# Single-pass float32r counting matmuls for the expert ranking, with the constant matrices staged through the first-layer activation buffer

A Trainium2 kernel in raw Bass, reviewed for correctness before it was run.

## The reference

~~~python
import numpy as np
import jax
import jax.numpy as jnp
def _softmax(x, axis=-1):
    return jax.nn.softmax(x, axis=axis)
def _gelu(x):
    return jax.nn.gelu(x, approximate=True)
def _silu(x):
    return jax.nn.silu(x)
def _sigmoid(x):
    return jax.nn.sigmoid(x)
def _layernorm(x, axis=-1, eps=1e-05):
    m = jnp.mean(x, axis=axis, keepdims=True)
    v = jnp.var(x, axis=axis, keepdims=True)
    return (x - m) / jnp.sqrt(v + eps)
def _scatter_add(tgt, idx, src, axis=0):
    return tgt.at[idx].add(src)
def _segment_sum(src, seg, n):
    return jax.ops.segment_sum(src, seg, n)
kernel_name = 'mk_seq_postln_d1_jaxref_r8_bedf1a'
def setup_inputs(seed: int=0):
    np.random.seed(seed)
    _w = jnp.asarray
    def _L0_attn_setup():
        import jax, jax.numpy as jnp
        import numpy as np
        HIDDEN = 256
        HEADS = 8
        HEAD_DIM = HIDDEN // HEADS
        EPS = 1e-05
        def _position_thetas(head_dim, scale=10000.0):
            x = jnp.linspace(0.0, 1.0, head_dim // 2)
            thetas = 1.0 / scale ** x
            return jnp.repeat(thetas, 2)
        def _decay_gammas(num_heads):
            x = jnp.linspace(np.log(1 / 32), np.log(1 / 64), num_heads)
            return 1.0 - jnp.exp(x)
        def _decay_mask(n, s, gammas):
            qpos = jnp.arange(n, dtype=jnp.float32)[:, None]
            kpos = jnp.arange(s, dtype=jnp.float32)[None, :]
            dist = qpos - kpos
            dist = jnp.where(dist < 0, jnp.inf, dist)
            return gammas[:, None, None] ** dist[None]
        def _multiply_by_i(x):
            xe = x[..., ::2]
            xo = x[..., 1::2]
            return jnp.stack((-xo, xe), axis=-1).reshape(x.shape)
        def _theta_shift(x, sin, cos):
            return x * cos + _multiply_by_i(x) * sin
        key = jax.random.key(seed)
        ks = jax.random.split(key, 10)
        std = 0.02
        x = jax.random.normal(ks[0], (2, 512, HIDDEN), dtype=jnp.float32)
        def lin(k):
            return jax.random.normal(k, (HIDDEN, HIDDEN), dtype=jnp.float32) * std
        return {'x': x, 'w_q': lin(ks[1]), 'b_q': jnp.zeros((HIDDEN,), jnp.float32), 'w_k': lin(ks[2]), 'b_k': jnp.zeros((HIDDEN,), jnp.float32), 'w_v': lin(ks[3]), 'b_v': jnp.zeros((HIDDEN,), jnp.float32), 'w_g': lin(ks[4]), 'b_g': jnp.zeros((HIDDEN,), jnp.float32), 'w_o': lin(ks[5]), 'b_o': jnp.zeros((HIDDEN,), jnp.float32), 'gn_weight': jnp.ones((HIDDEN,), jnp.float32), 'gn_bias': jnp.zeros((HIDDEN,), jnp.float32)}
    _L0_attn_in = _L0_attn_setup()
    def _L0_ffn_setup():
        import jax, jax.numpy as jnp
        import numpy as np
        E, H, I = (8, 256, 512)
        TOP_K = 1
        B, S = (1, 256)
        key = jax.random.key(seed)
        ks = jax.random.split(key, 7)
        std = 0.02
        return {'hidden_states': jax.random.normal(ks[0], (B, S, H), dtype=jnp.float32), 'router_w': jax.random.normal(ks[1], (E, H), dtype=jnp.float32) * std, 'gate_up_proj': jax.random.normal(ks[2], (E, H, 2 * I), dtype=jnp.float32) * std, 'down_proj': jax.random.normal(ks[3], (E, I, H), dtype=jnp.float32) * std, 'shared_gate_w': jax.random.normal(ks[4], (H, I), dtype=jnp.float32) * std, 'shared_up_w': jax.random.normal(ks[5], (H, I), dtype=jnp.float32) * std, 'shared_down_w': jax.random.normal(ks[6], (I, H), dtype=jnp.float32) * std}
    _L0_ffn_in = _L0_ffn_setup()
    _d = {'L0_attn_x': _L0_attn_in['x'], 'L0_attn_w_q': _L0_attn_in['w_q'], 'L0_attn_b_q': _L0_attn_in['b_q'], 'L0_attn_w_k': _L0_attn_in['w_k'], 'L0_attn_b_k': _L0_attn_in['b_k'], 'L0_attn_w_v': _L0_attn_in['w_v'], 'L0_attn_b_v': _L0_attn_in['b_v'], 'L0_attn_w_g': _L0_attn_in['w_g'], 'L0_attn_b_g': _L0_attn_in['b_g'], 'L0_attn_w_o': _L0_attn_in['w_o'], 'L0_attn_b_o': _L0_attn_in['b_o'], 'L0_attn_gn_weight': _L0_attn_in['gn_weight'], 'L0_attn_gn_bias': _L0_attn_in['gn_bias'], 'L0_ffn_router_w': _L0_ffn_in['router_w'], 'L0_ffn_gate_up_proj': _L0_ffn_in['gate_up_proj'], 'L0_ffn_down_proj': _L0_ffn_in['down_proj'], 'L0_ffn_shared_gate_w': _L0_ffn_in['shared_gate_w'], 'L0_ffn_shared_up_w': _L0_ffn_in['shared_up_w'], 'L0_ffn_shared_down_w': _L0_ffn_in['shared_down_w']}
    _x0 = _d['L0_attn_x']
    _d['L0_attn_x'] = jax.random.normal(jax.random.fold_in(jax.random.key(seed), 1), (16, 256, 256), dtype=_x0.dtype)
    del _x0
    return _d
def reference(L0_attn_x, L0_attn_w_q, L0_attn_b_q, L0_attn_w_k, L0_attn_b_k, L0_attn_w_v, L0_attn_b_v, L0_attn_w_g, L0_attn_b_g, L0_attn_w_o, L0_attn_b_o, L0_attn_gn_weight, L0_attn_gn_bias, L0_ffn_router_w, L0_ffn_gate_up_proj, L0_ffn_down_proj, L0_ffn_shared_gate_w, L0_ffn_shared_up_w, L0_ffn_shared_down_w):
    def _L0_attn_ref(x, w_q, b_q, w_k, b_k, w_v, b_v, w_g, b_g, w_o, b_o, gn_weight, gn_bias):
        import jax, jax.numpy as jnp
        import numpy as np
        HIDDEN = 256
        HEADS = 8
        HEAD_DIM = HIDDEN // HEADS
        EPS = 1e-05
        def _position_thetas(head_dim, scale=10000.0):
            x = jnp.linspace(0.0, 1.0, head_dim // 2)
            thetas = 1.0 / scale ** x
            return jnp.repeat(thetas, 2)
        def _decay_gammas(num_heads):
            x = jnp.linspace(np.log(1 / 32), np.log(1 / 64), num_heads)
            return 1.0 - jnp.exp(x)
        def _decay_mask(n, s, gammas):
            qpos = jnp.arange(n, dtype=jnp.float32)[:, None]
            kpos = jnp.arange(s, dtype=jnp.float32)[None, :]
            dist = qpos - kpos
            dist = jnp.where(dist < 0, jnp.inf, dist)
            return gammas[:, None, None] ** dist[None]
        def _multiply_by_i(x):
            xe = x[..., ::2]
            xo = x[..., 1::2]
            return jnp.stack((-xo, xe), axis=-1).reshape(x.shape)
        def _theta_shift(x, sin, cos):
            return x * cos + _multiply_by_i(x) * sin
        B, N, _ = x.shape
        q = x @ w_q + b_q
        k = x @ w_k + b_k
        v = x @ w_v + b_v
        g = x @ w_g + b_g
        def split(t):
            return t.reshape(B, N, HEADS, HEAD_DIM).transpose(0, 2, 1, 3)
        q, k, v = (split(q), split(k), split(v))
        thetas = _position_thetas(HEAD_DIM)
        pos = jnp.arange(N, dtype=jnp.float32)[:, None] * thetas[None, :]
        sin = jnp.sin(pos)[None, None]
        cos = jnp.cos(pos)[None, None]
        q = _theta_shift(q, sin, cos)
        k = _theta_shift(k, sin, cos)
        gammas = _decay_gammas(HEADS)
        mask = _decay_mask(N, N, gammas)
        scale = HEAD_DIM ** 0.5
        sim = jnp.einsum('bhnd,bhsd->bhns', q, k / scale) * mask[None]
        ret = jnp.einsum('bhns,bhsd->bhnd', sim, v)
        ret = ret.transpose(0, 2, 1, 3).reshape(B, N, HIDDEN)
        r = ret.reshape(B, N, HEADS, HEAD_DIM)
        mean = r.mean(axis=-1, keepdims=True)
        var = r.var(axis=-1, keepdims=True)
        r = (r - mean) / jnp.sqrt(var + EPS)
        ret = r.reshape(B, N, HIDDEN) * gn_weight + gn_bias
        gate = jax.nn.silu(g) * ret
        return gate @ w_o + b_o
    def _L0_ffn_ref(hidden_states, router_w, gate_up_proj, down_proj, shared_gate_w, shared_up_w, shared_down_w):
        import jax, jax.numpy as jnp
        import numpy as np
        E, H, I = (8, 256, 512)
        TOP_K = 1
        B, S = (1, 256)
        orig_shape = hidden_states.shape
        x = hidden_states.reshape(-1, H)
        T = x.shape[0]
        logits = x @ router_w.T
        top_vals, top_idx = jax.lax.top_k(logits, TOP_K)
        scores = jnp.full_like(logits, -jnp.inf)
        scores = scores.at[jnp.arange(T)[:, None], top_idx].set(top_vals)
        scores = jax.nn.sigmoid(scores.astype(jnp.float32)).astype(logits.dtype)
        xr = x[None, :, :] * scores.T[:, :, None]
        gate_up = jnp.einsum('eth,ehf->etf', xr, gate_up_proj)
        gate, up = jnp.split(gate_up, 2, axis=-1)
        routed = jnp.einsum('etf,efh->eth', up * jax.nn.silu(gate), down_proj)
        routed_sum = routed.sum(axis=0)
        shared = jax.nn.silu(x @ shared_gate_w) * (x @ shared_up_w) @ shared_down_w
        return (shared + routed_sum).reshape(orig_shape)
    x = L0_attn_x
    x = _layernorm(x + _L0_attn_ref(x, L0_attn_w_q, L0_attn_b_q, L0_attn_w_k, L0_attn_b_k, L0_attn_w_v, L0_attn_b_v, L0_attn_w_g, L0_attn_b_g, L0_attn_w_o, L0_attn_b_o, L0_attn_gn_weight, L0_attn_gn_bias), axis=-1)
    x = _layernorm(x + _L0_ffn_ref(x, L0_ffn_router_w, L0_ffn_gate_up_proj, L0_ffn_down_proj, L0_ffn_shared_gate_w, L0_ffn_shared_up_w, L0_ffn_shared_down_w), axis=-1)
    return x
_drawn_inputs = setup_inputs
def setup_inputs(seed=0):
    import zlib
    import numpy as np
    out = dict(_drawn_inputs(seed))
    spreads = {'L0_attn_b_q': (0.0, 0.409),
     'L0_attn_b_k': (0.0, 0.1),
     'L0_attn_b_v': (0.0, 0.1),
     'L0_attn_b_g': (0.0, 0.441),
     'L0_attn_b_o': (0.0, 0.1),
     'L0_attn_gn_weight': (1.0, 0.6),
     'L0_attn_gn_bias': (0.0, 0.8)}
    factors = {'L0_ffn_router_w': 6.642,
     'L0_ffn_gate_up_proj': 6.261,
     'L0_ffn_down_proj': 6.254,
     'L0_ffn_shared_gate_w': 8.0,
     'L0_ffn_shared_up_w': 8.0,
     'L0_ffn_shared_down_w': 8.0}
    for name, (base, spread) in spreads.items():
        noise = np.random.default_rng([zlib.crc32(name.encode()), seed]).standard_normal(out[name].shape)
        drawn = base * np.exp(spread * noise) if base else spread * noise
        out[name] = jnp.asarray(drawn.astype(out[name].dtype))
    for name, factor in factors.items():
        out[name] = (out[name] * factor).astype(out[name].dtype)
    return out
~~~

## The kernel before

This version passed the check below.

Parts that the change does not touch are left out, as marked.

~~~python
from contextlib import ExitStack
import numpy as np
import concourse.bass as bass
from concourse import mybir
F32 = mybir.dt.float32
F32R = mybir.dt.float32r
I32 = mybir.dt.int32
ALU = mybir.AluOpType
ACT = mybir.ActivationFunctionType
X = mybir.AxisListType.X
P = 128
SEQS, SEQ, D = 16, 256, 256
HEADS = 8
HD = D // HEADS
HALF = HD // 2
PAIRS = SEQS // 2
TOK = 2 * SEQ
TILES = TOK // P
NTILE = SEQS * SEQ // P
KT = D // P
EXPERTS, FF = 8, 512
FT = FF // P
SLOTS = NTILE + EXPERTS - 1
TOKENS = SEQS * SEQ
EARLY = NTILE - TILES - (EXPERTS - 1)
ROWS = 5
BLANKS = 7
OUTS = 4
TURNS = 8
SEATS = (EXPERTS - 1) * TOKENS + SLOTS * P
SEAT = 3
EPS = 1e-5
N_IN = 8
ROUTE = 13
PASSES = ((0, 0), (0, 1), (1, 0))
def build(nc, x, w_q, b_q, w_k, b_k, w_v, b_v, w_g, b_g, w_o, b_o, gn_w, gn_b, router_w,
          gate_up, down, sh_gate, sh_up, sh_down, x_t, rotation, squares, token_seats, free_seats, out):
    ctx = ExitStack()
    with ctx:
        def scratch(name, shape, dt=F32):
            return nc.dram_tensor(name, shape, dt, kind="Internal").ap()
        def f32(ap):
            return ap.bitcast(F32)
        def tensors(stack):
            return lambda name, shape, dt=F32: stack.enter_context(nc.sbuf_tensor(name, shape, dt))
        xz_d = scratch("xz_d", [TOKENS + 1, 2 * D])
        seat_d = scratch("seat_d", [SEATS, SEAT], I32)
        sb = tensors(ctx)
        ident = sb("ident", [P, P])
        causal = sb("causal", [P, P])
        before = sb("before", [P, P])
        ones = sb("ones", [P, P])
        priority = sb("priority", [P, EXPERTS])
        slot_no = sb("slot_no", [P, SLOTS])
        warm = sb("warm", [P, 1])
        minus_half = sb("minus_half", [P, TILES * HEADS])
        bias_qk = sb("bias_qk", [P, 2, 2])
        bias_v = sb("bias_v", [P, D])
        bias_g = sb("bias_g", [P, KT])
        bias_o = sb("bias_o", [P, D])
        norm_w = sb("norm_w", [P, KT])
        norm_b = sb("norm_b", [P, KT])
        wr = sb("wr", [P, KT, 2, EXPERTS], F32R)
        raw_r = sb("raw_r", [P, KT, EXPERTS])
        mean_v = sb("mean_v", [P, KT, HEADS])
        mean_b = sb("mean_b", [P, HEADS])
        wo = sb("wo", [P, KT, D])
# ... lines 68 to 77 left out
        early_end = sb("early_end", [P, EXPERTS])
        early_n = sb("early_n", [P, EXPERTS])
        passed = sb("passed", [P, EARLY, EXPERTS - 1])
        skipped = sb("skipped", [P, EARLY, EXPERTS - 1])
        slot_e = sb("slot_e", [P, SLOTS])
        slot_ei = sb("slot_ei", [P, SLOTS], I32)
        slot_r = sb("slot_r", [P, SLOTS])
        slot_row = sb("slot_row", [P, SLOTS])
        slot_ri = sb("slot_ri", [P, SLOTS], I32)
        rest = sb("rest", [P, 2 * TOK - 2 * EARLY * (EXPERTS - 1) - 5 * SLOTS - 8 * EXPERTS])
        seats = sb("seats", [P, NTILE, SEAT], I32)
        stage = sb("stage", [P, TILES, SEAT], I32)
        place_i = sb("place_i", [P, TILES], I32)
        logits = sb("logits", [P, TILES, EXPERTS])
        top = sb("top", [P, TILES])
        hot = sb("hot", [P, TILES, EXPERTS])
        ranked = sb("ranked", [P, TILES, EXPERTS])
        first_of = sb("first_of", [P, TILES])
        start = sb("start", [P, TILES + 1, EXPERTS])
        spot = sb("spot", [P, TILES, EXPERTS])
        place = sb("place", [P, TILES])
        minus_one = sb("minus_one", [P, TILES])
        inv_e = sb("inv_e", [P, TILES])
        powed = sb("powed", [P, TILES])
        powed1 = sb("powed1", [P, TILES])
        zero = sb("zero", [P, EXPERTS])
        region = sb("region", [P, EXPERTS])
        seat = sb("seat", [P, SLOTS, SEAT], I32)
        x1T = sb("x1T", [P, 2, KT, TOK], F32R)
        x1 = sb("x1", [P, TILES, D])
        places = ExitStack()
        with places:
# ... lines 110 to 177 left out
        duo = [ctx.enter_context(nc.psum_tensor(f"duo{i}", [P, 2, 512], F32)) for i in range(4)]
# ... lines 179 to 198 left out
        def new(name):
            return ctx.enter_context(nc.semaphore(name))
        class sig:
# ... lines 202 to 205 left out
            c_in = new("c_in")
            r_in = new("r_in")
            wqk_in = new("wqk_in")
            wv_in = new("wv_in")
# ... lines 210 to 262 left out
            h_top = new("h_top")
            h_rest = new("h_rest")
            wsd_hi = new("wsd_hi")
            wsd_lo = new("wsd_lo")
            lgT_ps = new("lgT_ps")
            lgT_ok = new("lgT_ok")
            lg_ps = new("lg_ps")
            lg_ok = new("lg_ok")
            dn_ps = new("dn_ps")
            zs_ok = new("zs_ok")
            zs_out = new("zs_out")
            zero_ok = new("zero_ok")
            zrow_out = new("zrow_out")
            free_out = new("free_out")
            route = new("route")
            hot_ok = new("hot_ok")
            rank_ps = new("rank_ps")
            place_ok = new("place_ok")
            pow_ok = new("pow_ok")
            pow1_ok = new("pow1_ok")
            score_ok = new("score_ok")
            ids_ok = new("ids_ok")
            scat = new("scat")
            plan = new("plan")
            plan_ok = new("plan_ok")
            egu_in = [new(f"egu_in{e}") for e in range(EXPERTS)]
            edn_in = new("edn_in")
            ew_hi = new("ew_hi")
            ew_lo = new("ew_lo")
            ew_lo2 = new("ew_lo2")
            xsT_ps = new("xsT_ps")
# ... lines 294 to 314 left out
        def x1_of(p):
            return x1_last if p == PAIRS - 1 else x1
        def in_parts(a):
            return 1 <= a < PAIRS - 1
# ... lines 319 to 332 left out
        def spread(vector, n=D):
            return bass.AP(vector.tensor, 0, [[0, P], [1, n]])
        def over(ap, n):
            return bass.AP(ap.tensor, ap.offset, [list(ap.ap[0]), [0, n], *[list(a) for a in ap.ap[1:]]])
        def each(ap, n):
# ... lines 338 to 340 left out
        def _(sp):
# ... lines 342 to 354 left out
            sp.wait_ge(sig.xT_lo, KT)
            sp.dma_start(x_in[:, :, :], x_t[1].rearrange("p (k n) -> p k n", k=KT)).then_inc(sig.xin, 16)
            sp.wait_ge(sig.rot_in[3], 16)
            sp.wait_ge(sig.wg_in, 16)
            sp.dma_start(raw_gu[:, 0, :, :], sh_gate.rearrange("(k p) n -> p k n", p=P)).then_inc(sig.raw_in, 16)
            sp.dma_start(raw_gu[:, 1, :, :], sh_up.rearrange("(k p) n -> p k n", p=P)).then_inc(sig.raw_in, 16)
            sp.dma_start(raw_r[:, :, :], router_w.rearrange("p (k e) -> p k e", k=KT)).then_inc(sig.raw_in, 16)
            sp.dma_start(ident[:, :], squares[:, 0:P]).then_inc(sig.ident_in, 16)
            sp.dma_start(causal[:, :], squares[:, P:2 * P]).then_inc(sig.ident_in, 16)
            sp.dma_start(wo[:, :, :], w_o.rearrange("(k p) n -> p k n", p=P)).then_inc(sig.c_in, 16)
            sp.dma_start(bias_o[:, :], spread(b_o)).then_inc(sig.c_in, 16)
            sp.dma_start(norm_w[:, :], gn_w.rearrange("(p k) -> p k", k=KT)).then_inc(sig.c_in, 16)
            sp.dma_start(norm_b[:, :], gn_b.rearrange("(p k) -> p k", k=KT)).then_inc(sig.c_in, 16)
            sp.dma_start(x_res[:, :, :], tile_rows(x, 0, TILES)).then_inc(sig.xres_in, 16)
            sp.dma_start(wsd[:, :, :], sh_down.rearrange("(k p) n -> p k n", p=P)).then_inc(sig.r_in, 16)
            sp.dma_start(before[:, :], squares[:, 2 * P:3 * P]).then_inc(sig.r_in, 16)
            sp.dma_start(ones[:, :], squares[:, 3 * P:4 * P]).then_inc(sig.r_in, 16)
            sp.dma_start(priority[:, :], squares[:, 4 * P:4 * P + EXPERTS]).then_inc(sig.r_in, 16)
            sp.dma_start(slot_no[:, :], squares[:, 4 * P + EXPERTS:4 * P + EXPERTS + SLOTS]).then_inc(sig.r_in, 16)
            o = 4 * P + EXPERTS + SLOTS
            sp.dma_start(region[:, :], squares[:, o:o + EXPERTS]).then_inc(sig.r_in, 16)
            sp.dma_start(start[:, TILES, :], squares[:, o:o + EXPERTS]).then_inc(sig.r_in, 16)
            sp.dma_start(seats[:, :, :], token_seats.rearrange("p (t c) -> p t c", c=SEAT)).then_inc(sig.r_in, 16)
            sp.dma_start(seat_d, free_seats).then_inc(sig.free_out, 16)
            def gate_up_in(e):
                sp.dma_start(w_gu[:, e, :, :], gate_up[e].rearrange("(k p) n -> p k n", p=P))\
                    .then_inc(sig.egu_in[e], 16)
            gate_up_in(EXPERTS - 2)
            def step(t):
                if t and has(t + 1):
                    sp.wait_ge(sig.xT_lo, KT * (t + 1))
                    sp.dma_start(x_in[:, :, :], x_t[t + 1].rearrange("p (k n) -> p k n", k=KT)).then_inc(sig.xin, 16)
# ... lines 387 to 439 left out
        def _(act):
# ... lines 441 to 448 left out
            def x_hi(t):
                for k in range(KT):
                    act.wait_ge(sig.xin, 16 * (t + 1))
                    if t > 1:
                        act.wait_ge(sig.g_ps, KT * (t if t > 2 else t - 1))
                        act.wait_ge(sig.qk_ps, 4 * (t if t > 2 else t - 1))
                    nc.scalar.activation(xT_of(t)[:, 0, k, :], x_in[:, k, :], ACT.Copy).then_inc(sig.xT_hi, 1)
            x_hi(0)
            act.wait_ge(sig.wqk_in, 16 * 2)
            for g in range(2):
                cols = slice(P * g, P * (g + 1))
                nc.scalar.activation(wqk[:, :, 0, :, cols], raw_qk[:, :, :, cols], ACT.Copy).then_inc(sig.w_hi, 1)
            act.wait_ge(sig.center, 4)
            nc.scalar.activation(wvg[:, 0, :, 0:D], raw_vg[:, :, 0:D], ACT.Copy).then_inc(sig.w_hi, 1)
            act.wait_ge(sig.wg_in, 16)
            nc.scalar.activation(wvg[:, 0, :, D:2 * D], raw_vg[:, :, D:2 * D], ACT.Copy).then_inc(sig.w_hi, 1)
            def off_diagonal(a, j):
                act.wait_ge(sig.s_ps, 8 * a + j + 1)
                act.wait_ge(sig.av_ps, at(4 * a + j // 2 - 1))
                nc.scalar.activation(sims[:, j % 4, :, 1, :], sim_duo(a, j)[:, :, P:2 * P], ACT.Copy)\
                    .then_inc(sig.s_off, 1)
            def ret_copy(a, g):
                act.wait_ge(sig.av_ps, 4 * a + 2 * g + 2)
                act.wait_ge(sig.var_ok, 2 * a)
                nc.scalar.activation(retT[:, g, :], duo[2][:, g, :], ACT.Copy).then_inc(sig.retT_ok, 1)
            def squared(a):
                for i in range(2):
# ... lines 476 to 478 left out
            def x1_hi(f):
                for k in range(KT):
# ... lines 481 to 483 left out
                    if f == 0:
                        act.wait_ge(sig.g_ps, KT * 2)
                        act.wait_ge(sig.qk_ps, 4 * 2)
                    nc.scalar.activation(x1T[:, 0, k, :], x1T_duo(f)[:, k, :], ACT.Copy).then_inc(sig.x1T_hi, 1)
            def gate_act(t, parts=range(KT)):
                for k in parts:
# ... lines 490 to 494 left out
            def logits_copy(f):
                act.wait_ge(sig.lgT_ps, f + 1)
                act.wait_ge(sig.lg_ps, f)
                nc.scalar.activation(lgT[:, :], x1_duo(f)[0:2 * EXPERTS, 0, :], ACT.Copy).then_inc(sig.lgT_ok, 1)
            def shared_act(f, j):
                act.wait_ge(sig.gu_ps, 2 * FT * f + 2 * j + 1)
# ... lines 501 to 503 left out
            def h_high(f, j):
                if h_parts(f):
                    act.wait_ge(sig.h_ok, FT * f + j + 1)
                    act.wait_ge(sig.dn_ps, 2 * f)
                    nc.scalar.activation(hT_hi[:, j, :], s_act[:, j % 2, :], ACT.Copy).then_inc(sig.h_top, 1)
            def y_scaled(a):
                for k in range(KT):
                    act.wait_ge(sig.c_in, 16 * 4)
                    act.wait_ge(sig.yT_ps, a + 1)
                    act.wait_ge(sig.o_ps, 2 * a)
                    nc.scalar.activation(yT[:, k, :], duo[3][:, k, :], ACT.Identity, bias=norm_b[:, k:k + 1],
                                         scale=norm_w[:, k:k + 1]).then_inc(sig.yT_n, 1)
            def y_top(a):
                for k in range(KT):
                    act.wait_ge(sig.yT_ok, KT * a + k + 1)
                    nc.scalar.activation(yT_hi[:, k, :], yT[:, k, :], ACT.Copy).then_inc(sig.yT_top, 1)
            def first_norm(f):
                act.wait_ge(sig.nmr_ok, f + 1)
                if x1_of(f) is x1:
                    act.wait_ge(sig.x1_out, 16 * f)
                    act.wait_ge(sig.x1T_ps, KT * f)
                    act.wait_ge(sig.zs_ok, 2 * f)
                for q in range(TILES):
                    nc.scalar.activation(x1_of(f)[:, q, :], x_res[:, q, :], ACT.Identity, bias=nmr[:, q:q + 1],
                                         scale=ln_r[:, q:q + 1]).then_inc(sig.x1_ok, 1)
            def expert_hi(e):
                act.wait_ge(sig.egu_in[e], 16)
                if e < 2:
                    act.wait_ge(sig.g_ps, KT * PAIRS)
                    act.wait_ge(sig.xT_lo, KT * PAIRS)
                elif e < 4:
                    act.wait_ge(sig.av_ps, 4 * PAIRS)
                elif e == 4:
                    act.wait_ge(sig.var_ok, 2 * PAIRS)
                elif e == 5:
                    act.wait_ge(sig.o_ps, 2 * PAIRS)
                elif e == 7:
                    act.wait_ge(sig.o_ps, 2 * (PAIRS - 1))
                nc.scalar.activation(w_gu_hi[:, e, :, :], w_gu[:, e, :, :], ACT.Copy).then_inc(sig.ew_hi, 1)
            def later_weights_hi():
                act.wait_ge(sig.raw_in, 16 * 3)
                nc.scalar.activation(wsgu[:, :, 0, :, :], raw_gu[:, :, :, :], ACT.Copy).then_inc(sig.w_hi, 1)
                nc.scalar.activation(wr[:, :, 0, :], raw_r[:, :, :], ACT.Copy).then_inc(sig.w_hi, 1)
                act.wait_ge(sig.c_in, 16 * 4)
                act.wait_ge(sig.w_lo, 4)
                nc.scalar.activation(wo_s[:, 0, :, :], wo[:, :, :], ACT.Copy).then_inc(sig.w_hi, 1)
            x_hi(1)
            gate_act(0)
            for t in range(1, PAIRS + 2):
# ... lines 553 to 605 left out
                    h_high(f, 2)
                    if t == PAIRS:
                        expert_hi(3)
                    shared_act(f, 3)
                    h_high(f, 3)
                    if t == PAIRS:
                        expert_hi(4)
                if has(a) and t < PAIRS:
                    y_scaled(a)
                    if in_parts(a):
                        y_top(a)
                    if t == 3:
                        expert_hi(EXPERTS - 2)
                    if t == 1:
                        act.wait_ge(sig.r_in, 16 * N_IN)
                        act.wait_ge(sig.w_lo, 4)
                        nc.scalar.activation(wsd_s[:, 0, :, :], wsd[:, :, :], ACT.Copy).then_inc(sig.wsd_hi, 1)
            act.wait_ge(sig.gu_ps, 2 * FT * PAIRS)
            for e in range(4):
                act.dma_start(w_dn[:, e, :, :], down[e].rearrange("(k p) n -> p k n", p=P)).then_inc(sig.edn_in, 16)
            def rows_hi(s):
                if is_slot(s):
                    act.wait_ge(sig.xsT_ps, at(s + 1))
                    act.wait_ge(sig.eg_ps, at(2 * s))
                    nc.scalar.activation(xsT[:, 0, :, :], duo[3][:, 0, 0:D].rearrange("p (k n) -> p k n", k=KT),
                                         ACT.Copy).then_inc(sig.xsT_hi, 1)
            rows_hi(0)
            for s in range(SLOTS):
                act.wait_ge(sig.eg_ps, 2 * s + 1)
                if s:
                    act.wait_ge(sig.eh_ok, s)
# ... lines 637 to 640 left out
                if s:
                    act.wait_ge(sig.ed_ps, s)
                nc.scalar.activation(ehT[:, :, :], duo[2][:, 0, :].rearrange("p (f n) -> p f n", f=FT), ACT.Copy)\
                    .then_inc(sig.ehT_ok, 1)
        @block.gpsimd
        def _(pool):
# ... lines 647 to 671 left out
            def residual(a):
                pool.wait_ge(sig.c_in, 16 * 4)
                pool.wait_ge(sig.xres_in, 16 * (a + 1))
                nc.gpsimd.tensor_tensor(x_res[:, :, :], x_res[:, :, :], over(bias_o[:, :], TILES),
                                        ALU.add).then_inc(sig.xb_ok, 1)
            def norm_scales(f):
                pool.wait_ge(sig.mv_ok, TILES * (f + 1))
                nc.gpsimd.tensor_scalar(ln_e[:, :], mv[:, :, 1], EPS, None, ALU.add).then_inc(sig.lne_ok, 1)
                nc.gpsimd.tensor_tensor(nm[:, :], mv[:, :, 0], minus_one[:, :], ALU.mult).then_inc(sig.nm_ok, 1)
                pool.wait_ge(sig.lne_ok, f + 1)
                pool.wait_ge(sig.x1_ok, TILES * f)
# ... lines 683 to 685 left out
                pool.wait_ge(sig.lnr_ok, f + 1)
                nc.gpsimd.tensor_tensor(nmr[:, :], nm[:, :], ln_r[:, :], ALU.mult).then_inc(sig.nmr_ok, 1)
            def expert_rest(e, n):
                pool.wait_ge(sig.ew_hi, n)
                nc.gpsimd.tensor_tensor(w_gu[:, e, :, :].bitcast(F32R), w_gu[:, e, :, :], f32(w_gu_hi[:, e, :, :]),
                                        ALU.subtract).then_inc(sig.ew_lo2, 1)
            def seat_scores(p):
                pool.wait_ge(sig.scat, 16 * TILES * p)
                pool.wait_ge(sig.free_out, 16)
                pool.wait_ge(sig.r_in, 16 * N_IN)
                nc.gpsimd.tensor_copy(stage[:, :, 0:2], seats[:, TILES * p:TILES * p + TILES, 0:2])\
                    .then_inc(sig.ids_ok, 1)
                pool.wait_ge(sig.route, ROUTE * p + 2)
                nc.gpsimd.tensor_tensor(powed[:, :], inv_e[:, :], top[:, :], ALU.pow).then_inc(sig.pow_ok, 1)
                pool.wait_ge(sig.pow_ok, p + 1)
# ... lines 701 to 781 left out
        def _(dve):
# ... lines 783 to 787 left out
            def products(t, s):
# ... lines 789 to 792 left out
                if t == 0:
                    dve.wait_ge(sig.rot_in[s], 16)
                for f, to in enumerate((turned, cross)):
                    last = nc.vector.scalar_tensor_tensor(
                        out=to[:, g, side, :].rearrange("p (b n) -> p b n", b=2),
                        in0=q_k_bank(t, s).rearrange("p (b n) -> p b n", b=2),
                        scalar=bias_qk[:, side, g:g + 1],
                        in1=over(rot[:, 4 * side + 2 * g + f, :], 2), op0=ALU.add, op1=ALU.mult)
                last.then_inc(sig.prod_ok, 1)
            def swap(t, g):
# ... lines 803 to 806 left out
            def masked(a, quad):
                for j in range(2 * quad, 2 * quad + 2):
# ... lines 809 to 811 left out
                    mask = bass.AP(causal[:, :].tensor, 0, [[P, P], [0, 2], [0, 2], [1, P]])
                    nc.vector.tensor_tensor(sims[:, j % 4, :, 0::2, :], src, mask, ALU.mult).then_inc(sig.s_diag, 1)
            def v_biased(t):
                for i in range(2):
                    dve.wait_ge(sig.v_ps, 2 * t + i + 1)
                    dve.wait_ge(sig.av_ps, 4 * t)
                    nc.vector.tensor_tensor(v[:, 2 * i:2 * i + 2, :], duo[0][:, i, :].rearrange("p (q n) -> p q n", q=2),
                                            over(bias_v[:, :], 2), ALU.add).then_inc(sig.v_ok, 1)
            def x1_lo(f):
                for k in range(KT):
# ... lines 822 to 831 left out
            def group_norm(a, halves=range(2)):
                if a == 0:
                    dve.wait_ge(sig.zrow_out, 16)
                for i in halves:
                    dve.wait_ge(sig.rstd_ok, 2 * a + i + 1)
                    dve.wait_ge(sig.yT_ps, a)
                    nc.vector.tensor_tensor(
                        y[:, 2 * i:2 * i + 2, :].rearrange("p q (h d) -> p (q h) d", d=HD),
                        duo[3][:, i, :].rearrange("p (h d) -> p h d", d=HD),
                        each(rstd[:, 16 * i:16 * i + 16], HD), ALU.mult)\
                        .then_inc(sig.rn_ok, 1)
            def gated(a):
                for k in range(KT):
                    dve.wait_ge(sig.yT_n, KT * a + k + 1)
                    dve.wait_ge(sig.gate_ok, KT * a + k + 1)
                    nc.vector.tensor_tensor(yT[:, k, :], yT[:, k, :], gateT[:, a % 2, k, :], ALU.mult)\
                        .then_inc(sig.yT_ok, 1)
            def y_rest(a):
# ... lines 850 to 853 left out
            def shared_product(f, j):
# ... lines 855 to 857 left out
                to = s_act[:, j % 2, :] if h_parts(f) else hT[:, j, :]
                nc.vector.tensor_tensor(to, duo[j % 2][:, 1, :], s_act[:, j % 2, :], ALU.mult)\
                    .then_inc(sig.h_ok, 1)
            def h_low(f, j):
# ... lines 862 to 922 left out
            def plan_early():
                dve.wait_ge(sig.route, ROUTE * (PAIRS - 1))
                nc.vector.memset(zero[:, :], 0.0).then_inc(sig.plan, 1)
                counted(1, 0)
                nc.vector.tensor_tensor_scan(early_end[:, :], slots_f[:, :], zero[:, :], 0.0, ALU.add, ALU.add)\
                    .then_inc(sig.plan, 1)
                nc.vector.tensor_scalar(skip[:, :], slots_f[:, :], -float(P), float(TOKENS), ALU.mult, ALU.add)\
                    .then_inc(sig.plan, 1)
                dve.wait_ge(sig.plan, 7)
                nc.vector.tensor_tensor(passed[:, :, :], each(slot_no[:, 0:EARLY], EXPERTS - 1),
                                        over(early_end[:, 0:EXPERTS - 1], EARLY), ALU.is_ge).then_inc(sig.plan, 1)
                dve.wait_ge(sig.plan, 8)
                nc.vector.tensor_tensor(skipped[:, :, :], passed[:, :, :], over(skip[:, 0:EXPERTS - 1], EARLY), ALU.mult)\
                    .then_inc(sig.plan, 1)
                nc.vector.tensor_reduce(slot_e[:, 0:EARLY], passed[:, :, :], X, ALU.add).then_inc(sig.plan, 1)
# ... lines 938 to 940 left out
                nc.vector.scalar_tensor_tensor(out=slot_row[:, 0:EARLY], in0=slot_no[:, 0:EARLY], scalar=float(P),
                                               in1=slot_r[:, 0:EARLY], op0=ALU.mult, op1=ALU.add).then_inc(sig.plan, 1)
                nc.vector.tensor_copy(slot_ei[:, 0:EARLY], slot_e[:, 0:EARLY]).then_inc(sig.plan_ok, 1)
                dve.wait_ge(sig.plan, 12)
                nc.vector.tensor_copy(slot_ri[:, 0:EARLY], slot_row[:, 0:EARLY]).then_inc(sig.plan_ok, 1)
            def plan_counts():
                dve.wait_ge(sig.route, ROUTE * PAIRS)
                counted(12, P - 1)
                nc.vector.tensor_scalar(early_end[:, :], early_end[:, :], float(EARLY), None, ALU.min).then_inc(sig.plan, 1)
# ... lines 950 to 960 left out
            def plan_late():
                late = SLOTS - EARLY
                dve.wait_ge(sig.plan, 22)
                nc.vector.tensor_tensor(passed[:, 0:late, :], each(slot_no[:, 0:late], EXPERTS - 1),
                                        over(slot_end[:, 0:EXPERTS - 1], late), ALU.is_ge).then_inc(sig.plan, 1)
                nc.vector.tensor_scalar(skip[:, 0:EXPERTS - 1], skip[:, 0:EXPERTS - 1], float(P), float(TOKENS),
                                        ALU.mult, ALU.add).then_inc(sig.plan, 1)
                dve.wait_ge(sig.plan, 24)
                nc.vector.tensor_tensor(skipped[:, 0:late, :], passed[:, 0:late, :], over(skip[:, 0:EXPERTS - 1], late),
                                        ALU.mult).then_inc(sig.plan, 1)
                nc.vector.tensor_reduce(slot_e[:, EARLY:SLOTS], passed[:, 0:late, :], X, ALU.add).then_inc(sig.plan, 1)
                nc.vector.tensor_scalar(slot_row[:, EARLY:SLOTS], slot_no[:, 0:late], early_n[:, 0:1], float(P),
                                        ALU.add, ALU.mult).then_inc(sig.plan, 1)
                dve.wait_ge(sig.plan, 25)
                nc.vector.tensor_reduce(slot_r[:, EARLY:SLOTS], skipped[:, 0:late, :], X, ALU.add).then_inc(sig.plan, 1)
# ... lines 976 to 979 left out
                dve.wait_ge(sig.plan, 29)
                nc.vector.tensor_copy(slot_ri[:, EARLY:SLOTS], slot_row[:, EARLY:SLOTS]).then_inc(sig.plan_ok, 1)
            def choose(p):
                dve.wait_ge(sig.lg_ps, p + 1)
                dve.wait_ge(sig.r_in, 16 * N_IN)
                parts = x1_duo(p)[:, 1, 0:2 * TILES * EXPERTS].rearrange("p (q h e) -> p q h e", h=2, e=EXPERTS)
                nc.vector.tensor_reduce(logits[:, :, :], parts.rearrange("p q h e -> p q e h"), X, ALU.add)\
                    .then_inc(sig.route, 1)
                dve.wait_ge(sig.route, at(ROUTE * p + 1))
                dve.wait_ge(sig.pow_ok, at(p))
                nc.vector.tensor_reduce(top[:, :], logits[:, :, :], X, ALU.max).then_inc(sig.route, 1)
                dve.wait_ge(sig.route, at(ROUTE * p + 2))
                nc.vector.tensor_tensor(hot[:, :, :], logits[:, :, :], each(top[:, :], EXPERTS), ALU.is_equal)\
                    .then_inc(sig.route, 1)
                dve.wait_ge(sig.route, at(ROUTE * p + 3))
                nc.vector.tensor_tensor(ranked[:, :, :], hot[:, :, :], over(priority[:, :], TILES), ALU.mult)\
                    .then_inc(sig.route, 1)
                dve.wait_ge(sig.route, at(ROUTE * p + 4))
                nc.vector.tensor_reduce(first_of[:, :], ranked[:, :, :], X, ALU.max).then_inc(sig.route, 1)
                dve.wait_ge(sig.route, at(ROUTE * p + 5))
                nc.vector.tensor_tensor(hot[:, :, :], ranked[:, :, :], each(first_of[:, :], EXPERTS), ALU.is_equal)\
                    .then_inc(sig.hot_ok, 1)
            def go_on(p):
                dve.wait_ge(sig.route, at(ROUTE * p))
                nc.vector.tensor_copy(start[:, 0, :], start[:, TILES, :]).then_inc(sig.route, 1)
            def find_seats(p):
                dve.wait_ge(sig.rank_ps, at(p + 1))
                totals = x1_duo(p)[:, 1, 3 * TILES * EXPERTS:4 * TILES * EXPERTS].rearrange("p (q e) -> p q e", e=EXPERTS)
                ranks = x1_duo(p)[:, 1, 2 * TILES * EXPERTS:3 * TILES * EXPERTS].rearrange("p (q e) -> p q e", e=EXPERTS)
                for q in range(TILES):
                    dve.wait_ge(sig.route, at(ROUTE * p + 6 + q))
                    nc.vector.tensor_tensor(start[:, q + 1, :], start[:, q, :], totals[:, q, :], ALU.add)\
                        .then_inc(sig.route, 1)
                dve.wait_ge(sig.route, at(ROUTE * p + 10))
                nc.vector.tensor_tensor(spot[:, :, :], ranks, start[:, 0:TILES, :], ALU.add).then_inc(sig.route, 1)
                dve.wait_ge(sig.route, at(ROUTE * p + 11))
                dve.wait_ge(sig.hot_ok, at(p + 1))
                nc.vector.tensor_tensor(spot[:, :, :], spot[:, :, :], hot[:, :, :], ALU.mult).then_inc(sig.route, 1)
                dve.wait_ge(sig.route, at(ROUTE * p + 12))
                nc.vector.tensor_reduce(place[:, :], spot[:, :, :], X, ALU.add).then_inc(sig.route, 1)
                dve.wait_ge(sig.route, at(ROUTE * p + 13))
                dve.wait_ge(sig.scat, at(16 * TILES * p))
                nc.vector.tensor_copy(place_i[:, :], place[:, :]).then_inc(sig.place_ok, 1)
            nc.vector.memset(y[:, 0:2, :], 0.0).then_inc(sig.blank_ok, 1)
            x_lo(0)
            dve.wait_ge(sig.wqk_in, 16 * 2)
            for g in range(2):
                cols = slice(P * g, P * (g + 1))
                dve.wait_ge(sig.w_hi, g + 1)
                nc.vector.tensor_tensor(wqk[:, :, 1, :, cols], raw_qk[:, :, :, cols], f32(wqk[:, :, 0, :, cols]),
                                        ALU.subtract).then_inc(sig.w_lo, 1)
            def rest_of_vg(n, cols):
                dve.wait_ge(sig.w_hi, n)
# ... lines 1033 to 1043 left out
            for k in range(KT):
                nc.vector.scalar_tensor_tensor(out=v_heads[:, k], in0=each(mean_v[:, k, :], HD), scalar=-1.0 / HD,
                                               in1=v_heads[:, k], op0=ALU.mult, op1=ALU.add).then_inc(sig.center, 1)
            products(0, 1)
            rest_of_vg(3, slice(0, D))
            nc.vector.scalar_tensor_tensor(out=b_heads, in0=each(mean_b[:, :], HD), scalar=-1.0 / HD,
                                           in1=b_heads, op0=ALU.mult, op1=ALU.add).then_inc(sig.center, 1)
            swap(0, 0)
            rest_of_vg(4, slice(D, 2 * D))
# ... lines 1053 to 1170 left out
            def slot_act(s):
# ... lines 1172 to 1175 left out
                nc.vector.scalar_tensor_tensor(out=eh[:, :], in0=duo[s % 2][:, 1, :], scalar=f32(seat[:, s, :])[:, 2:3],
                                               in1=e_act[:, :], op0=ALU.mult, op1=ALU.mult).then_inc(sig.eh_ok, 1)
            def slot_sum(s):
                dve.wait_ge(sig.ed_ps, s + 1)
# ... lines 1180 to 1188 left out
            def slot_norm(s):
                dve.wait_ge(sig.mv2_ok, s + 1)
                dve.wait_ge(sig.lnr2_ok, s + 1)
                nc.vector.tensor_scalar(of[:, s % OUTS, :], of[:, s % OUTS, :], mv2[:, s % 2, 0:1],
                                        ln2_r[:, s % 2:s % 2 + 1], ALU.subtract, ALU.mult).then_inc(sig.of_ok, 1)
            rows_lo(0)
            shared_sum(PAIRS - 1, 1)
# ... lines 1196 to 1213 left out
        def _(pe):
            mm = nc.tensor.matmul
            def three(out_, left, right, kt, start=True, stop=True):
                for k in range(kt):
                    for n, (a, b) in enumerate(PASSES):
                        last = mm(out_, left(a, k), right(b, k), start=start and k == 0 and n == 0,
                                  stop=stop and k == kt - 1 and n == len(PASSES) - 1)
                return last
            def project(t, s):
                side, g = s % 2, s // 2
                if t == 0:
                    pe.wait_ge(sig.xT_hi, KT)
                    pe.wait_ge(sig.w_hi, g + 1)
                    for n, (a, b) in enumerate(PASSES):
                        if n == 1:
                            pe.wait_ge(sig.xT_lo, KT)
# ... lines 1230 to 1351 left out
            def router(f):
                pe.wait_ge(sig.x1T_lo, KT * (f + 1))
                if f == 0:
                    pe.wait_ge(sig.w_lo, 6)
                    pe.wait_ge(sig.r_in, 16 * N_IN)
                for k in range(KT):
                    for part in range(2):
# ... lines 1359 to 1370 left out
                            pe.wait_ge(sig.s_diag, 8 * (f + 2))
                        else:
                            pe.wait_ge(sig.h_ok, FT * f)
                    else:
                        pe.wait_ge(sig.h_ok, FT * f + j - 1)
                three(duo[j % 2][:, i, :], lambda part, k: wsgu[:, i, part, k, j * P:(j + 1) * P],
                      lambda part, k: x1T[:, part, k, :], KT).then_inc(sig.gu_ps, 1)
            def logits_transposes(f):
                pe.wait_ge(sig.lgT_ok, f + 1)
                for q in range(TILES):
                    last = nc.tensor.transpose(x1_duo(f)[:, 1, 2 * q * EXPERTS:2 * (q + 1) * EXPERTS],
                                               lgT[:, q * P:(q + 1) * P], ident[0:2 * EXPERTS, 0:2 * EXPERTS])
                last.then_inc(sig.lg_ps, 1)
            def rank(f):
                pe.wait_ge(sig.hot_ok, f + 1)
                w = TILES * EXPERTS
                flat = hot[:, :, :].rearrange("p t e -> p (t e)")
                mm(x1_duo(f)[:, 1, 2 * w:3 * w], before[:, :], flat, start=True, stop=True)
                mm(x1_duo(f)[:, 1, 3 * w:4 * w], ones[:, :], flat, start=True, stop=True).then_inc(sig.rank_ps, 1)
            def y_transposes(a):
                pe.wait_ge(sig.rn_ok, 2 * (a + 1))
                for k in range(KT):
                    for q in range(TILES):
                        last = nc.tensor.transpose(duo[3][:, k, q * P:(q + 1) * P], y[:, q, k * P:(k + 1) * P], ident[:, :])
                last.then_inc(sig.yT_ps, 1)
            def slot_transposes(s):
                if is_slot(s):
                    if s == 0:
                        pe.wait_ge(sig.lgT_ok, PAIRS)
                    rows_wait(pe, s)
                    pe.wait_ge(sig.xsT_lo, at(s))
# ... lines 1402 to 1404 left out
            def shared_down(f, half):
                def down_part(q, parts):
                    if h_parts(f):
                        for n in parts:
                            for m, (a, b) in enumerate(PASSES):
                                left = hT_lo(n) if a else hT_hi[:, n, :]
                                last = mm(duo[2][:, q // 2, D * (q % 2):D * (q % 2 + 1)], left[:, q * P:(q + 1) * P],
# ... lines 1412 to 1417 left out
                if half == 0:
                    if f == PAIRS - 1:
                        pe.wait_ge(sig.zs_ok, 2 * f)
                    else:
                        pe.wait_ge(sig.route, ROUTE * f + 11)
                    if f == 0:
                        pe.wait_ge(sig.wsd_lo, 1)
# ... lines 1425 to 1605 left out
_INS = ["L0_attn_x", "L0_attn_w_q", "L0_attn_b_q", "L0_attn_w_k", "L0_attn_b_k", "L0_attn_w_v", "L0_attn_b_v",
# ... lines 1607 to 1609 left out
def kernel(**inputs):
# ... lines 1611 to 1614 left out
    def give(name, a):
        arrays[name] = a
        args.append(nc.dram_tensor(name, a.shape, mybir.dt.from_np(a.dtype), kind="ExternalInput").ap())
# ... lines 1618 to 1632 left out
    args.append(nc.dram_tensor("out_rows", (TOKENS + P, D), F32, kind="ExternalOutput").ap())
# ... lines 1634 to 1637 left out
~~~

## The change

The two matmuls that rank tokens and total them per expert use only zeros and ones, so float32r operands give the same exact counts at a lower PE cost than fp32. `before`, `ones` and `hot` therefore become float32r tiles. The two constant squares are loaded as fp32 into `x1`, which is idle until the first LayerNorm, and ScalarE copies them into the float32r tiles. A new semaphore, `counts_ok`, keeps the first LayerNorm and the first ranking matmul behind those copies.

~~~diff
--- before.py
+++ after.py
@@ -47,10 +47,10 @@
         seat_d = scratch("seat_d", [SEATS, SEAT], I32)
         sb = tensors(ctx)
         ident = sb("ident", [P, P])
         causal = sb("causal", [P, P])
-        before = sb("before", [P, P])
-        ones = sb("ones", [P, P])
+        before = sb("before", [P, P], F32R)
+        ones = sb("ones", [P, P], F32R)
         priority = sb("priority", [P, EXPERTS])
         slot_no = sb("slot_no", [P, SLOTS])
         warm = sb("warm", [P, 1])
         minus_half = sb("minus_half", [P, TILES * HEADS])
@@ -89,9 +89,9 @@
         stage = sb("stage", [P, TILES, SEAT], I32)
         place_i = sb("place_i", [P, TILES], I32)
         logits = sb("logits", [P, TILES, EXPERTS])
         top = sb("top", [P, TILES])
-        hot = sb("hot", [P, TILES, EXPERTS])
+        hot = sb("hot", [P, TILES, EXPERTS], F32R)
         ranked = sb("ranked", [P, TILES, EXPERTS])
         first_of = sb("first_of", [P, TILES])
         start = sb("start", [P, TILES + 1, EXPERTS])
         spot = sb("spot", [P, TILES, EXPERTS])
@@ -274,8 +274,9 @@
             zero_ok = new("zero_ok")
             zrow_out = new("zrow_out")
             free_out = new("free_out")
             route = new("route")
+            counts_ok = new("counts_ok")
             hot_ok = new("hot_ok")
             rank_ps = new("rank_ps")
             place_ok = new("place_ok")
             pow_ok = new("pow_ok")
@@ -366,10 +367,10 @@
             sp.dma_start(norm_w[:, :], gn_w.rearrange("(p k) -> p k", k=KT)).then_inc(sig.c_in, 16)
             sp.dma_start(norm_b[:, :], gn_b.rearrange("(p k) -> p k", k=KT)).then_inc(sig.c_in, 16)
             sp.dma_start(x_res[:, :, :], tile_rows(x, 0, TILES)).then_inc(sig.xres_in, 16)
             sp.dma_start(wsd[:, :, :], sh_down.rearrange("(k p) n -> p k n", p=P)).then_inc(sig.r_in, 16)
-            sp.dma_start(before[:, :], squares[:, 2 * P:3 * P]).then_inc(sig.r_in, 16)
-            sp.dma_start(ones[:, :], squares[:, 3 * P:4 * P]).then_inc(sig.r_in, 16)
+            sp.dma_start(x1[:, 0, 0:P], squares[:, 2 * P:3 * P]).then_inc(sig.r_in, 16)
+            sp.dma_start(x1[:, 0, P:2 * P], squares[:, 3 * P:4 * P]).then_inc(sig.r_in, 16)
             sp.dma_start(priority[:, :], squares[:, 4 * P:4 * P + EXPERTS]).then_inc(sig.r_in, 16)
             sp.dma_start(slot_no[:, :], squares[:, 4 * P + EXPERTS:4 * P + EXPERTS + SLOTS]).then_inc(sig.r_in, 16)
             o = 4 * P + EXPERTS + SLOTS
             sp.dma_start(region[:, :], squares[:, o:o + EXPERTS]).then_inc(sig.r_in, 16)
@@ -518,8 +519,10 @@
                     act.wait_ge(sig.yT_ok, KT * a + k + 1)
                     nc.scalar.activation(yT_hi[:, k, :], yT[:, k, :], ACT.Copy).then_inc(sig.yT_top, 1)
             def first_norm(f):
                 act.wait_ge(sig.nmr_ok, f + 1)
+                if f == 0:
+                    act.wait_ge(sig.counts_ok, 2)
                 if x1_of(f) is x1:
                     act.wait_ge(sig.x1_out, 16 * f)
                     act.wait_ge(sig.x1T_ps, KT * f)
                     act.wait_ge(sig.zs_ok, 2 * f)
@@ -617,8 +620,10 @@
                     if t == 3:
                         expert_hi(EXPERTS - 2)
                     if t == 1:
                         act.wait_ge(sig.r_in, 16 * N_IN)
+                        for n, exact in enumerate((before, ones)):
+                            nc.scalar.activation(exact[:, :], x1[:, 0, n * P:(n + 1) * P], ACT.Copy).then_inc(sig.counts_ok, 1)
                         act.wait_ge(sig.w_lo, 4)
                         nc.scalar.activation(wsd_s[:, 0, :, :], wsd[:, :, :], ACT.Copy).then_inc(sig.wsd_hi, 1)
             act.wait_ge(sig.gu_ps, 2 * FT * PAIRS)
             for e in range(4):
@@ -991,9 +996,9 @@
                 dve.wait_ge(sig.route, at(ROUTE * p + 2))
                 nc.vector.tensor_tensor(hot[:, :, :], logits[:, :, :], each(top[:, :], EXPERTS), ALU.is_equal)\
                     .then_inc(sig.route, 1)
                 dve.wait_ge(sig.route, at(ROUTE * p + 3))
-                nc.vector.tensor_tensor(ranked[:, :, :], hot[:, :, :], over(priority[:, :], TILES), ALU.mult)\
+                nc.vector.tensor_tensor(ranked[:, :, :], f32(hot[:, :, :]), over(priority[:, :], TILES), ALU.mult)\
                     .then_inc(sig.route, 1)
                 dve.wait_ge(sig.route, at(ROUTE * p + 4))
                 nc.vector.tensor_reduce(first_of[:, :], ranked[:, :, :], X, ALU.max).then_inc(sig.route, 1)
                 dve.wait_ge(sig.route, at(ROUTE * p + 5))
@@ -1013,9 +1018,9 @@
                 dve.wait_ge(sig.route, at(ROUTE * p + 10))
                 nc.vector.tensor_tensor(spot[:, :, :], ranks, start[:, 0:TILES, :], ALU.add).then_inc(sig.route, 1)
                 dve.wait_ge(sig.route, at(ROUTE * p + 11))
                 dve.wait_ge(sig.hot_ok, at(p + 1))
-                nc.vector.tensor_tensor(spot[:, :, :], spot[:, :, :], hot[:, :, :], ALU.mult).then_inc(sig.route, 1)
+                nc.vector.tensor_tensor(spot[:, :, :], spot[:, :, :], f32(hot[:, :, :]), ALU.mult).then_inc(sig.route, 1)
                 dve.wait_ge(sig.route, at(ROUTE * p + 12))
                 nc.vector.tensor_reduce(place[:, :], spot[:, :, :], X, ALU.add).then_inc(sig.route, 1)
                 dve.wait_ge(sig.route, at(ROUTE * p + 13))
                 dve.wait_ge(sig.scat, at(16 * TILES * p))
@@ -1382,8 +1387,10 @@
                                                lgT[:, q * P:(q + 1) * P], ident[0:2 * EXPERTS, 0:2 * EXPERTS])
                 last.then_inc(sig.lg_ps, 1)
             def rank(f):
                 pe.wait_ge(sig.hot_ok, f + 1)
+                if f == 0:
+                    pe.wait_ge(sig.counts_ok, 2)
                 w = TILES * EXPERTS
                 flat = hot[:, :, :].rearrange("p t e -> p (t e)")
                 mm(x1_duo(f)[:, 1, 2 * w:3 * w], before[:, :], flat, start=True, stop=True)
                 mm(x1_duo(f)[:, 1, 3 * w:4 * w], ones[:, :], flat, start=True, stop=True).then_inc(sig.rank_ps, 1)
~~~

## The check

The check is the build for the chip, then a run in the instruction-level simulator with its race detector on. The run must end, and the outputs must be finite and agree with the reference within bounds. The ways it can end:

A. it passes
B. a data race: two accesses to the same memory (SBUF, PSUM or DRAM) that nothing orders, a PSUM bank conflict among them
C. a semaphore race: a wait that different increments can meet, or an increment or clear that is not ordered with a wait and can change what the wait sees
D. deadlock or hang: instructions wait on each other for ever, whether the build finds the cycle, the simulator stops, or the run times out
E. NaN or inf turns up in an output or on the way
F. wrong values: finite, but they differ from the reference by more than the check allows
G. a read of memory that was never written or still holds another tile's data, or an access out of bounds
H. the build refuses the kernel: no space, an operand or instruction that the hardware rules do not allow, or a check of the builder such as low-precision accumulation
I. the chip stops the program with an error

## The review, before the run

**Staging in `x1`.** SP now writes `x1[:, 0, 0:P]` and `x1[:, 0, P:2 * P]`. D is 256 = 2P, so both halves fit in row 0 and do not overlap.
- The reader is ScalarE at t == 1, behind `act.wait_ge(sig.r_in, 16 * N_IN)`. The `r_in` loads are still wsd, two squares, priority, slot_no, region, start and seats: 8 × 16 = 128, the value waited for. A wait for the full total leaves no room for a partial DMA completion.
- The next visible writer of `x1` is `first_norm(0)`, also on ScalarE. It comes later in program order and waits for `counts_ok` 2, so the copies' reads have finished. The DMA writes precede the same engine's `r_in` wait, so write-after-write is ordered too.
- Readers of the real `x1` wait on increments made after `first_norm`.
- An earlier use of `x1` in omitted lines would be a race. The one early scratch use in view, the zero row, points to `y`: `nc.vector.memset(y[:, 0:2, :], 0.0)`, with `group_norm(0)` waiting on `zrow_out` before it writes `y`. `x1` is allocated on the outer stack, before `places` opens, so it should not share bytes with the temporary tensors.

**`counts_ok`.** Two copies run once, at t == 1, for a total of 2. Both waits are for 2, and ScalarE is the only incrementer. There is no clear and no second trip.

**Deadlock.** ScalarE waits on its own semaphore in `first_norm(0)`, so the copies must come earlier in its stream.
- They follow `y_scaled(0)` in the t == 1 trip.
- `first_norm(0)` needs `nmr_ok`, which needs the output projection of pair 0, hence `yT_n` from `y_scaled(0)`. Nothing follows the copies in that trip except the wsd copy, so `first_norm(0)` falls in a later trip.
- The `r_in` wait was already at this place, so no new blocking on SP appears.
- PE reaches `rank(0)` only after `hot_ok`, which descends from `first_norm(0)`; its extra wait is already satisfied by then.

**float32r operand rules.** All operands of both matmuls are now F32R: `before`, `ones` and `flat`.
- Each is produced by an instruction writing F32R: a ScalarE Copy for the constants and VectorE `is_equal` for `hot`. Existing code writes F32R the same way (`wqk`, `w_gu_hi`).
- The loads go fp32 to fp32. A direct DMA to float32r would be a cast, which the Trainium skill's "DMA: Bandwidth & Descriptors" page allows only from GpSimd; staging avoids that.
- The moving size is 32 contiguous columns, and the outputs are columns 64:96 and 96:128 of one bank. Both are even and aligned.
- The visible VectorE reads of `hot` became `f32(hot[:, :, :])`, the bitcast already used elsewhere.
- An omitted matmul pairing `ones` or `before` with an fp32 operand would be refused, but both names appear to serve `rank` alone.

**PSUM.** The two matmuls keep `start=True, stop=True` and the same bank. The second `start` clears written-bits, not data, and neither group accumulates afterwards. The logits in columns 0:64 are handled as before.

**Reuse of `hot`.** `choose(p + 1)` overwrites `hot` after `find_seats(p)` has waited for `rank_ps` p + 1 on the same VectorE stream. The change leaves this alone. The `before` and `ones` tiles are written once, and PE's wait at f == 0 covers later trips.

**Numerics.** By their role, `before` and `ones` hold only 0 and 1, and `hot` does by `is_equal`. These survive float32r rounding, and sums up to 128 are exact in fp32 PSUM. `ranked`, `spot` and `place` see the same values as before.

**Resources.** There is one more semaphore and no new SBUF. The visible list suggests the count is below the 256 on the core, of which some are reserved.

**Least trusted place:** the borrowed `x1` row, since omitted lines could touch it early, followed by omitted uses of the retyped tiles. The visible waits close both in the code shown.

A 90%, B 3%, C 1%, D 1%, E 0.5%, F 1%, G 0.5%, H 2.5%, I 0.5%

Forecast: A.

## The result

The version passed the check. It also gave the right result on a Trainium2 chip.

## An earlier try

An earlier version of this change failed with a data race:

~~~text
RaceCondition: Single-core race (core 0)
WRITE(x1) without proper synchronization with prior op READ(x1) which is Activation instruction #47, but this WRITE is only synchronized with Activation instructions through #46.
Prior Instruction I-859 : ACT Activation wait:S[r_in]>=128 out=[dt.float32r@before_set:[[128, 128], [1, 128]]] in=[dt.float32@x1_set:[[1024, 128], [1, 128]], 0, 1, 0] func=ActivationFunctionType.Copy  update:S[counts_ok]++1
Current Instruction I-867 : ACT Activation wait:S[zs_ok]>=0 out=[dt.float32@x1_set:[[1024, 128], [1, 256]]] in=[dt.float32@x_res_set:[[1024, 128], [1, 256]], dt.float32@nmr_set:[[4, 128], [1, 1]], dt.float32@ln_r_set:[[4, 128], [1, 1]], 0] func=ActivationFunctionType.Identity  update:S[x1_ok]++1
~~~

From that version to this one:

~~~diff
--- before.py
+++ after.py
@@ -514,18 +514,20 @@
                     act.wait_ge(sig.o_ps, 2 * a)
                     nc.scalar.activation(yT[:, k, :], duo[3][:, k, :], ACT.Identity, bias=norm_b[:, k:k + 1],
                                          scale=norm_w[:, k:k + 1]).then_inc(sig.yT_n, 1)
             def y_top(a):
                 for k in range(KT):
                     act.wait_ge(sig.yT_ok, KT * a + k + 1)
                     nc.scalar.activation(yT_hi[:, k, :], yT[:, k, :], ACT.Copy).then_inc(sig.yT_top, 1)
             def first_norm(f):
                 act.wait_ge(sig.nmr_ok, f + 1)
+                if f == 0:
+                    act.wait_ge(sig.counts_ok, 2)
                 if x1_of(f) is x1:
                     act.wait_ge(sig.x1_out, 16 * f)
                     act.wait_ge(sig.x1T_ps, KT * f)
                     act.wait_ge(sig.zs_ok, 2 * f)
                 for q in range(TILES):
                     nc.scalar.activation(x1_of(f)[:, q, :], x_res[:, q, :], ACT.Identity, bias=nmr[:, q:q + 1],
                                          scale=ln_r[:, q:q + 1]).then_inc(sig.x1_ok, 1)
             def expert_hi(e):
                 act.wait_ge(sig.egu_in[e], 16)
~~~

## Which parts matter

Each of these was run through the same check:

- the change without its part at lines 370 to 371 (from `sp.dma_start(before[:, :], squares[:, 2 * P:3 * P]).then_inc(sig.r_in,`) of the kernel before: was refused by the build ("ValueError: only gpsimd can initiate dmas that cast (dtypes that differ, or float32r to float32r), but attempted to cast in_=AP(tensor=DRamTensorHandle(name='squares', shape=VecI64([128, 567]), dtype=dt.float32, base_partition=0, manual_sbuf_range=None, manual_base_name=None, donated_from=None), offset=256, ap=[[567, 128], [1, 128]], const_val=None, runtime_checks=(), dep_tracking_offset=None) to out=AP(tensor=SBTensorHandle(name='before', shape=VecI64([128, 128]), dtype=dt.float32r, base_partition=0, manual_sbuf_range=None, manual_base_name=None, donate")
- the change without its part at lines 522 to 621 (from `if x1_of(f) is x1:`) of the kernel before: deadlocked ("DeadlockException: Deadlock detected! / simulate(): machine quiescent with 40 timeline(s) still parked — deadlock: /   core 0 I-2039: parked on SemWait { wait: SyncWait { sync_type: semaphore, id: 182, ant_name: Some("place_ok"), wait_mode: sem_ge_imm, wait_value: Some(1), wait_reg: None }, receive_overhead_ns: 8 }")
- the change without its part at lines 1017 to 1386 (from `nc.vector.tensor_tensor(spot[:, :, :], spot[:, :, :], hot[:, :, :], AL`) of the kernel before: passed the check

## Why

**The borrowed row of `x1`.** Two accesses need ordering here.
- The SP loads write columns 0:128 and 128:256 of row 0. ScalarE reads them after `act.wait_ge(sig.r_in, 16 * N_IN)`.
- Eight loads still increment `r_in` (wsd, the two squares, priority, slot_no, region, start, seats). 8 × 16 = 128 is the full total, and the printed instruction I-859 shows `wait:S[r_in]>=128`.
- The copies' reads must end before `first_norm(0)` overwrites the row. The three older guards under `if x1_of(f) is x1:` are zero at f == 0: `16 * f`, `KT * f` and `2 * f`. I-867 shows `wait:S[zs_ok]>=0`.
- What remains is `nmr_ok`, which does not depend on the copies. The added `act.wait_ge(sig.counts_ok, 2)` is therefore the only direct ordering.

**The earlier try decides this point.** It differs only by lacking that wait, and it failed with a data race. The write of `x1` was ordered with Activation instructions through #46, and the read was #47.
- Both instructions are on ScalarE and in the right program order. The detector did not accept that as ordering.
- The code before the copies is `y_scaled(a)`, whose `yT_n` feeds the chain to `nmr_ok`. That would explain why #46 was covered and #47 was not, if `a` is 0 in that trip. The lines that set `a` are left out.
- The wait is for 2 because there are two copies. A wait for 1 would leave the read for `ones` uncovered; not run.

**The load dtype.** `before` and `ones` are now float32r, while `squares` is float32. With the loads still pointing straight at the tiles, the build refused: "only gpsimd can initiate dmas that cast". Loading fp32 into `x1` and converting with ScalarE avoids this.

**The count.** In the code shown, only the two copies raise `counts_ok`, once each, at t == 1. The run without the copies and the `first_norm` wait deadlocked.
- In code order, PE's `rank(0)` waits for `hot_ok`, then for `counts_ok` 2, then issues the matmuls that raise `rank_ps`.
- VectorE's `find_seats(0)` waits for `rank_ps` before anything else, and raises `place_ok` at its end.
- With no copies, `counts_ok` stays at 0, so `rank_ps` and `place_ok` never rise. The message shows a waiter parked on `place_ok` 1. That PE's wait is the root is read from the code; the message does not print it.

**PE's reads of `before` and `ones`.** The run without PE's wait, and without the `f32` view in `find_seats`, passed.
- The chain through `first_norm(0)` already orders the copies before `rank(0)`: `counts_ok` → first norm → `x1` → logits → `hot_ok`. PE's own wait is a second guard.
- The `f32` view on `hot` in that VectorE read is not required to pass the check either.

**Numbers.** `hot` comes from `is_equal`, so it holds 0 or 1. Each matmul sums at most 128 products, and the outputs came out right in the simulator and on the chip.

**Not settled.** No run shows whether the `f32` view in `ranked` is needed, or whether the float32r matmuls are faster. The contents of `squares` are left out, so "only zeros and ones" in `before` and `ones` rests on their role and on the passing result.

## On a chip

This version also gave the right result on a Trainium2 chip, and nothing is shown for other timings and other inputs. Whether ScalarE on the chip would have kept the order without the `counts_ok` wait in `first_norm` is not run; the Trainium skill's page "VectorE: DVE Perf Modes" reports stale same-engine reads after writes, which is a different hazard from the write after read here.

## The review in hindsight

The forecast was right. The deciding step was on the `x1` row: "It comes later in program order and waits for `counts_ok` 2, so the copies' reads have finished." It rested the order on the semaphore and not on program order alone, and the earlier try shows that program order would not have been enough for the race detector. The review did not say that the three guards under `if x1_of(f) is x1:` are all zero at f == 0 and that `nmr_ok` does not depend on the copies, which together make the new wait the sole direct ordering.

Two further steps were confirmed by runs. It said a direct load to float32r "would be a cast, which the Trainium skill's "DMA: Bandwidth & Descriptors" page allows only from GpSimd", and the build refused exactly that. It said of PE that "its extra wait is already satisfied by then", and the version without that wait passed.

The least trusted place, the borrowed `x1` row, was the place where the earlier version failed.

## What to carry to other kernels

When an idle buffer is borrowed for staging, evaluate every reuse guard of its regular writer at trip 0; guards of the form `16 * f` are all zero there, so check what orders the borrower's last read before that writer's first write; here it took a new wait in the writer. Do this even when the staging read and the next write are on one engine, since the race detector did not take ScalarE program order as ordering. When a tile is retyped to float32r, check its loads as well: the build refused the DMA from float32 to float32r issued from SP, saying that only gpsimd can initiate DMAs that cast.
